# A change to a kernel

A Trainium2 kernel in raw Bass. Each change is traced through the code before it is run; then its result is given, and at the end why.

## The inputs

The reference program's inputs, by name, type and shape:

~~~text
x: float32 [32, 32, 256]
itok_B_1_198: int32 [32]
itok_Bx257_0_4111: int32 [32, 257]
itok_B_37_3939: int32 [32]
L0_cond_weights: float32 [200, 32, 32]
L1_cond_Wq: float32 [256, 256]
L1_cond_Wk: float32 [128, 256]
L1_cond_Wv: float32 [128, 256]
L1_cond_Wo: float32 [256, 256]
L1_cond_q_norm_scale: float32 [32]
L1_cond_k_norm_scale: float32 [32]
L1_cond_k_blocks: float32 [4112, 4, 16, 32]
L1_cond_v_blocks: float32 [4112, 4, 16, 32]
~~~

## The kernel

This version passes the check below. Parts that the changes do not touch are left out, as marked.

~~~python
from contextlib import ExitStack
import numpy as np
import concourse.bass as bass
from concourse import mybir
P = 128
B, C, T = 32, 32, 256
S = 200
H, G, HD = 8, 4, 32
H2 = H // G
BLOCK, WINDOW, NBLK = 16, 128, 257
NPHYS = 16 * NBLK
THETA, EPS = 10000.0, 1e-06
SCALE = 256.0 ** -0.5
QB = P // C
NQ = B // QB
ROWS = B * C
QUAD = 32
MS = WINDOW // BLOCK
EN = 3
PART = 4
NE = EN * B
# ... lines 22 to 28 stand in the diff
BROW = BLOCK * KV
BIG = 8192.0
NOWHERE = 65536.0
# ... lines 32 to 42 left out
def two_pi_parts():
    parts, rest = [], 2 * np.pi
    for _ in range(2):
        scale = 2.0 ** (11 - np.floor(np.log2(rest)))
# ... lines 47 to 87 left out
def constants():
    where, width = const_slices()
    c = np.zeros((P, width), np.float32)
    p = np.arange(P)
# ... lines 92 to 97 stand in the diff
    c[:B, where["pick_j"]] = (np.arange(B)[:, None] // QB == np.arange(NQ)[None, :])
    c[:B, where["pick_b"]] = np.eye(B)
    holds = p % QB == 0
# ... lines 101 to 107 left out
    half = HD // 2
    c[:, where["inv_freq"]] = np.float32(1) / np.float32(THETA) ** (np.arange(half, dtype=np.float32) / half)
    c[:, where["quarter"]] = 0.25
# ... lines 111 to 117 stand in the diff
    c[:, where["unit_t"]] = p[:, None] % C
    c[:, where["ident"]] = np.eye(P)
# ... lines 120 to 126 stand in the diff
    return np.zeros((1, 1), np.float32), np.zeros((1, 1), np.float32)
def build(nc, x, cond, kv_len, tables_len, cond_w, w_qkv, w_o, q_scale, k_scale, kv_rows,
# ... lines 129 to 135 stand in the diff
            return ctx.enter_context(nc.sbuf_tensor(name, shape, dt))
        def sem(name):
            return ctx.enter_context(nc.semaphore(name))
        cst = sb("cst", [P, width - SPREAD_COLS])
        at_cst = {name: slice(w.start - SPREAD_COLS, w.stop - SPREAD_COLS) for name, w in where.items()}
        def const(name, rows=slice(0, P)):
            return cst[rows, at_cst[name]]
# ... lines 143 to 150 left out
        x_sb = sb("x_sb", [P, NQ, T])
        wqkv_sb = sb("wqkv_sb", [P, 2, 512])
        wo_sb = sb("wo_sb", [P, 2, T])
        nscale = sb("nscale", [P, 2, HD])
        wcd = sb("wcd", [P, NQ, C])
# ... lines 156 to 160 left out
        blk_i = sb("blk_i", [P, 3], I32)
        blk_f = sb("blk_f", [P, 3])
        KVm = sb("KVm", [P, 2, BROW])
        KVt = sb("KVt", [P, BROW])
# ... lines 165 to 172 left out
        kvr_f = sb("kvr_f", [P, 2, B])
        follows = sb("follows", [P, NE])
        reach_of = sb("reach_of", [P, 2, B, EN])
        entry_diag = sb("entry_diag", [P, NE])
# ... lines 177 to 180 left out
        idx_rep = sb("idx_rep", [P, 3], I32)
# ... lines 182 to 190 left out
        lo = sb("lo", [P, UNITS])
        hi = sb("hi", [P, UNITS])
        first_key = sb("first_key", [P, UNITS])
        middle = sb("middle", [P, UNITS])
        reach = sb("reach", [P, UNITS])
        mask = sb("mask", [P, UNITS, KEYS], BF16)
        away = mask[:, :, :].bitcast(F16)
        posf = sb("posf", [P, NQ])
        ang = sb("ang", [P, 2, NQ, HD // 2])
# ... lines 200 to 205 left out
        x1 = sb("x1", [P, NQ, T])
        xT = sb("xT", [P, NQ, 2, P])
# ... lines 208 to 211 left out
        warm = sb("warm", [P, 1])
        newkv = sb("newkv", [P, NQ, KV])
        q_cos = xT[:, :, :, :].rearrange("p j f r -> p j (f r)")
        q_sin = sb("q_sin", [P, NQ, H * HD])
# ... lines 216 to 221 stand in the diff
        nmax = sb("nmax", [P, UNITS, G])
        esum = sb("esum", [P, UNITS, G])
        rsum = sb("rsum", [P, UNITS, G])
        Pm = sb("Pm", [P, 3, G, KEYS])
        Pt = sb("Pt", [P, 2, G, 2, 64])
        PT2 = sb("PT2", [P, 2, G, P])
        def reused(t, at, shape):
            flat = t.rearrange("p b h t -> p (b h t)") if len(t.shape) == 4 else t
            n = int(np.prod(shape))
            names = "abc"[:len(shape)]
            return flat[:, at:at + n].rearrange(f"p ({' '.join(names)}) -> p {' '.join(names)}",
                                                **dict(zip(names, shape)))
        PT1 = reused(newkv[:, :, :].rearrange("p j n -> p (j n)"), 0, (2, G, P))
        oT = reused(newkv[:, :, :].rearrange("p j n -> p (j n)"), 2 * G * P, (2, H2, P))
        spread = KT[0:B, 6:10, :].rearrange("p b k -> p (b k)")[:, 0:SPREAD_COLS]
        spread_kv, spread_j, pick_kv = spread[:, 0:3 * P], spread[:, 3 * P:4 * P], spread[:, 4 * P:4 * P + NQ + B]
# ... lines 238 to 245 stand in the diff
        def two_tiles(i):
            return bank[i][:, :].rearrange("p (j n) -> p j n", j=2)
        ps_slots = (bank[4][:, 0:1], bank[5][:, 0:2])
# ... lines 249 to 254 left out
        ps_PT1, ps_PT2 = bank[4], bank[5]
        ps_oT = bank[6][:, 0:2 * P]
        ps_y = bank[7][:, 0:T]
# ... lines 258 to 264 stand in the diff
        slots_done = sem("slots_done")
        slots_ps = sem("slots_ps")
        pos_ps = sem("pos_ps")
# ... lines 268 to 270 left out
        blk_tail_here = sem("blk_tail_here")
        blk_main_here = sem("blk_main_here")
        tails_here = sem("tails_here")
        mains_here = [sem(f"mains_here{h}") for h in range(2)]
        tails_stored = sem("tails_stored")
        new_stored = sem("new_stored")
        tails_again = sem("tails_again")
        mains_again = [sem(f"mains_again{h}") for h in range(2)]
# ... lines 279 to 284 left out
        pos_done = sem("pos_done")
        turns_done = sem("turns_done")
        trig_arg = sem("trig_arg")
        trig_done = sem("trig_done")
# ... lines 289 to 294 stand in the diff
        rows_ps = sem("rows_ps")
        rows_taken = sem("rows_taken")
        idx_rep_done = sem("idx_rep_done")
        idx_dest_done = sem("idx_dest_done")
        xT_ps = sem("xT_ps")
# ... lines 300 to 307 stand in the diff
        tails_zero = sem("tails_zero")
        lengths_taken = sem("lengths_taken")
        kv_ps = sem("kv_ps")
# ... lines 311 to 313 left out
        newk_done = sem("newk_done")
        newv_done = sem("newv_done")
        qp_ps = sem("qp_ps")
# ... lines 317 to 320 left out
        qrow_done = sem("qrow_done")
        x1_ps = sem("x1_ps")
        x1_done = sem("x1_done")
# ... lines 324 to 346 left out
        def half(g):
            return slice(HALF * g, HALF * (g + 1))
        wqkv_rows = w_qkv.rearrange("(k p) n -> p k n", p=P)
# ... lines 350 to 356 stand in the diff
                                                                     SECOND_CONSTS))
        KT_ORDER = (0, 1, 2, 3, 8, 9, 10, 11, 4, 5, 6, 7)
        KT_ACT = KT_ORDER[0::2]
        def key_bank(n):
            return bank[n % 4 + (4 if n >= 8 else 0)]
        def copy_keys(copy, n):
            o = BLOCK // 4 * (n % 4)
            if 4 <= n < 8:
                return copy(KT[:, :, WINDOW:].rearrange("p b (e o) -> p b e o", o=BLOCK)[:, :, :, o:o + 4],
                            key_bank(n)[:, :].rearrange("p (o b e) -> p b e o", o=4, e=PART)[:, :, 0:EN, :])
# ... lines 367 to 372 stand in the diff
            x_rows = x.rearrange("(j p) f -> p j f", p=P)
            sp.dma_start(kv_col[:, :], kv_len.rearrange("(b a) -> b a", a=1)).then_inc(l_kvcol, 16)
# ... lines 375 to 388 stand in the diff
                    sp.wait_ge(mains_here[q // (NQ // 2)], 16)
                    sp.wait_ge(mains_again[q // (NQ // 2)], 16)
                for b in range(QB * q, QB * (q + 1)):
                    at = MS * (b % BH)
# ... lines 393 to 412 stand in the diff
                sp.wait_ge(y_done, q + 1)
                sp.dma_start(out_rows[:, q, :], x1[:, q, :]).then_inc(y_stored, 16)
            sp.wait_ge(y_stored, 16 * NQ)
        @block.gpsimd
        def _(pool):
            def pick(i):
                return bass.IndirectOffsetOnAxis(ap=i, axis=0)
# ... lines 420 to 426 stand in the diff
            pool.wait_ge(tails_zero, 2)
            pool.wait_ge(idx_table_done, 1)
            pool.indirect_dma_start(blk_i[:, 2:3], None, table_cells, pick(idx_table[:, 2:3]),
                                    bounds_check=B * (NBLK + 1) - 1, oob_is_err=False).then_inc(blk_tail_here, 16)
            pool.wait_ge(wsel_zero, 1)
            pool.wait_ge(cond_done, 1)
            pool.indirect_dma_start(wsel, None, cond_w, pick(cond_at[:, 0:1]),
                                    bounds_check=S - 1, oob_is_err=False).then_inc(wsel_here, 16)
            def main_cells(h):
                pool.indirect_dma_start(blk_i[:, h:h + 1], None, table_cells, pick(idx_table[:, h:h + 1]),
                                        bounds_check=B * (NBLK + 1) - 1, oob_is_err=False).then_inc(blk_main_here, 16)
            def mains(h):
                pool.indirect_dma_start(KVm[:, h, :], None, cache_blocks, pick(blk_i[:, h:h + 1]),
                                        bounds_check=NPHYS - 1, oob_is_err=False).then_inc(mains_here[h], 16)
            pool.wait_ge(blk_tail_here, 16)
            pool.indirect_dma_start(KVt[:, :], None, cache_blocks, pick(blk_i[:, 2:3]),
                                    bounds_check=NPHYS - 1, oob_is_err=False).then_inc(tails_here, 16)
# ... lines 444 to 484 stand in the diff
                                        inverse.to_broadcast([P, G, TAIL]), ALU.mult).then_inc(tail_norm_done, 1)
        @block.scalar
        def _(act):
            act.dma_start(cond_col[:, :], cond.rearrange("(b a) -> b a", a=1)).then_inc(l_condcol, 16)
            act.dma_start(cst[:, 0:first - lead], consts[:, lead:first]).then_inc(l_cst1, 16)
            act.dma_start(cst[:, first - lead:after_ident - lead], consts[:, first:after_ident]).then_inc(l_ident, 16)
            act.dma_start(cst[:, after_ident - lead:second - lead], consts[:, after_ident:second]).then_inc(l_cst2, 16)
            act_steps = [0]
            def act_step(ins):
                act_steps[0] += 1
# ... lines 495 to 518 stand in the diff
            nc.scalar.activation(turns[:, :, :, :], turns[:, :, :, :], ACT.Identity, bias=minus
# ... lines 520 to 529 stand in the diff
                                     two_tiles(k)[:, :, 0:G * HD].rearrange("p j (h d) -> p j h d", d=HD),
                                     ACT.Square).then_inc(k_sq_done, 1)
                nc.scalar.copy(newkv[:, 2 * k:2 * k + 2, G * HD:], two_tiles(k)[:, :, G * HD:]
                               ).then_inc(newv_done, 1)
            def key_norms(k):
# ... lines 535 to 588 stand in the diff
                    src = slice(QUAD * i, QUAD * (i + 1))
# ... lines 590 to 595 stand in the diff
            for n in KT_ACT:
                place_keys(n)
            def exps(u):
# ... lines 599 to 606 left out
            def copy_pt2(q):
# ... lines 608 to 610 left out
                nc.scalar.copy(PT2[:, q % 2, :, :].rearrange("p g m -> p (g m)"), ps_PT2[:, :]).then_inc(pt2_done, 1)
            def copy_ot(q):
# ... lines 613 to 615 left out
                nc.scalar.copy(oT[:, q % 2, :, :].rearrange("p h (i t) -> p i h t", i=QB),
                               ps_oT.rearrange("p (i h t) -> p i h t", i=QB, h=H2)).then_inc(ot_done, 1)
# ... lines 618 to 625 left out
        def _(dve):
            steps = [0]
            def step(ins):
                steps[0] += 1
                ins.then_inc(dve_own, 1)
            def sync():
                dve.wait_ge(dve_own, steps[0])
            def link(ins):
                step(ins)
                sync()
# ... lines 636 to 640 left out
            nc.vector.tensor_scalar(kv_picked[:, :], pick_kv, kv_f[:, 0:1], None, ALU.mult).then_inc(slots_done, 1)
# ... lines 642 to 644 left out
            for n, of in enumerate((slice(2, 3), slice(0, 2))):
# ... lines 646 to 650 left out
                if n == 1:
                    nc.vector.tensor_tensor(cond_at[:, :], ps_cond, const("cond_base"), ALU.add).then_inc(cond_done, 1)
            dve.wait_ge(pos_ps, 1)
            nc.vector.tensor_scalar(posf[:, :], ps_pos, const("row_t"), None, ALU.add).then_inc(pos_done, 1)
            step(nc.vector.tensor_copy(kvj_i[:, :], ps_pos))
# ... lines 656 to 661 stand in the diff
            step(nc.vector.tensor_scalar(blk_no[:, 0, :], pos_i[:, :], 4, None, ALU.arith_shift_right))
            link(nc.vector.tensor_scalar(blk_no[:, 1, :], kvj_i[:, :], 4, None, ALU.arith_shift_right))
            link(nc.vector.tensor_scalar(kvr_i[:, 1, :], kvr_i[:, 1, :], 4, None, ALU.arith_shift_right))
# ... lines 665 to 669 left out
            step(nc.vector.tensor_scalar(follows[:, :], const("entry_no"), const("entry"), None, ALU.is_gt))
            step(nc.vector.tensor_scalar(reach_of[:, 0, :, 0], kvr_f[:, 0, :], -1.0, float(BLOCK), ALU.mult, ALU.add))
            step(nc.vector.tensor_copy(reach_of[:, 1, :, 2], kvr_f[:, 0, :]))
            step(nc.vector.tensor_tensor(
# ... lines 674 to 700 stand in the diff
            nc.vector.tensor_tensor(
                wcd[:, :, :], turned[:, 0:C:QB, :],
# ... lines 703 to 708 stand in the diff
            link(nc.vector.tensor_scalar(ang[:, 1, :, :], ang[:, 1, :, :], PI / 2, None, ALU.add))
            nc.vector.tensor_scalar(ang[:, :, :, :], ang[:, :, :, :], PI, -PI, ALU.min, ALU.max).then_inc(trig_arg, 1)
            dve.wait_ge(entry_ps, 1)
# ... lines 712 to 742 left out
            def rotate_keys(k):
                dve.wait_ge(newv_done, k + 1)
                src = two_tiles(k)[:, :, 0:G * HD].rearrange("p j (h d) -> p j h d", d=HD)
                tile, tiles, at = 2 * k, slice(2 * k, 2 * k + 2), k % 2
# ... lines 747 to 751 left out
                nc.vector.tensor_reduce(ssk[:, tiles, :], sqk[:, tiles, :, :], X, ALU.add).then_inc(k_ss_done, 1)
# ... lines 753 to 755 left out
                link(nc.vector.reciprocal(ssk[:, tiles, :], ssk[:, tiles, :]))
                nc.vector.tensor_tensor(
                    newkv[:, tiles, 0:G * HD].rearrange("p j (h d) -> p j h d", d=HD), rk1[:, at, :, :, :],
# ... lines 759 to 764 stand in the diff
                e_hot[:, :, :].rearrange("p (a j) e -> p a j e", a=1).to_broadcast([P, 3, NQ, EN]), ALU.mult
            ).then_inc(rows_taken, 1)
            dve.wait_ge(rows_taken, 1)
# ... lines 768 to 775 left out
            nc.vector.scalar_tensor_tensor(idx_dest[:, :], lost[:, 0, :], -float(BLOCK), dest_f[:, :],
                                           ALU.add, ALU.add).then_inc(idx_dest_done, 1)
# ... lines 778 to 788 left out
            nc.vector.scalar_tensor_tensor(idx_rep[:, 0:2], rep_of[:, :], -1.0, no_rep[:, :],
                                           ALU.add, ALU.add).then_inc(idx_rep_done, 1)
# ... lines 791 to 793 left out
            for k in range(NQ // 2):
                dve.wait_ge(q_sq_done, k + 1)
                src = two_tiles(4 + k).rearrange("p j (h d) -> p j h d", d=HD)
                nc.vector.tensor_tensor(heads(q_cos, k), src, table(cosw, 0, 2 * k, 0, HD, H), ALU.mult
                                        ).then_inc(qrow_done, 1)
                nc.vector.tensor_tensor(heads(q_sin, k)[:, :, :, 0:nh], src[:, :, :, nh:],
                                        table(sinw, 0, 2 * k, 0, nh, H), ALU.mult).then_inc(qrow_done, 1)
                nc.vector.tensor_tensor(heads(q_sin, k)[:, :, :, nh:], src[:, :, :, 0:nh],
                                        table(sinw, 0, 2 * k, nh, nh, H), ALU.mult).then_inc(qrow_done, 1)
            for g in range(2):
                nc.vector.tensor_reduce(ssq[:, half(g), :], sqq[:, half(g), :, :], X, ALU.add).then_inc(q_ss_done, 1)
            for u in range(UNITS):
                dve.wait_ge(away_done, u + 1)
                nc.vector.tensor_scalar(mask[:, u, :], away[:, u, :], reach[:, u:u + 1], MASKED,
                                        ALU.is_gt, ALU.mult).then_inc(mask_done, 1)
            dve.wait_ge(q_rms_done, 2 * QB)
# ... lines 810 to 814 left out
            def masked(u):
                if u == 0:
                    dve.wait_ge(mask_done, UNITS)
# ... lines 818 to 834 left out
            def finish_y(q):
                dve.wait_ge(y_ps, q + 1)
                if q == 0:
                    dve.wait_ge(x1_done, NQ // 2)
                nc.vector.tensor_tensor(x1[:, q, :], ps_y, x1[:, q, :], ALU.add).then_inc(y_done, 1)
# ... lines 840 to 849 left out
        def _(pe):
            def x_columns(k):
                for j in range(2):
                    for f in range(2):
# ... lines 854 to 881 stand in the diff
                last = nc.tensor.matmul(ps_slots[0][:, :] if k == 2 else ps_slots[1][:, k:k + 1],
                                        spread_kv[:, P * k:P * (k + 1)], slot_f[:, :],
                                        start=(k != 1), stop=(k == 2), skip_group_check=True)
                if k == 2:
                    last.then_inc(slots_ps, 1)
# ... lines 887 to 895 left out
            pe.wait_ge(l_x[0], 16)
            x_columns(0)
            x_columns(1)
# ... lines 899 to 944 stand in the diff
                            last = nc.tensor.matmul(bank[4 + k][:, 256 * h + P * j:256 * h + P * (j + 1)],
# ... lines 946 to 958 stand in the diff
                    keys = slice((o + k) * KV, (o + k) * KV + G * HD)
                    if 4 <= n < 8:
                        last = nc.tensor.transpose(key_bank(n)[:, P * k:P * (k + 1)], KVt[:, keys], ident)
                    else:
                        last = nc.tensor.transpose(key_bank(n)[:, P * k:P * (k + 1)], KVm[:, n // 8, keys], ident)
                last.then_inc(kt_ps, 1)
            for n in KT_ORDER:
                if n in (0, 8):
                    pe.wait_ge(mains_here[n // 8], 16)
                    pe.wait_ge(mains_again[n // 8], 16)
                if n < 4:
                    pe.wait_ge(x1_done, n + 1)
                if n >= 8:
                    pe.wait_ge(qt_done, n - 7)
                if n == 4:
                    pe.wait_ge(tails_again, 16)
# ... lines 975 to 979 left out
            def scores(u):
# ... lines 981 to 983 left out
                for par in range(2):
                    b = 2 * u + par
                    for g in range(G):
                        if u >= 1 and par == 0:
                            pe.wait_ge(masked_done, G * (u - 1) + g + 1)
                        rows = slice(QUAD * g, QUAD * (g + 1))
                        last = nc.tensor.matmul(ps_S[g][64 * par:64 * (par + 1), 0:KEYS],
                                                QT[rows, b, :, :].rearrange("p h t -> p (h t)"), KT[rows, b, :],
                                                start=True, stop=True, skip_group_check=True)
                        if par == 1:
                            last.then_inc(s_ps[g], 1)
            def p_columns(u):
# ... lines 996 to 998 left out
                for g in range(G):
                    last = nc.tensor.transpose(ps_PT1[:, P * g:P * (g + 1)], Pm[:, u % 3, g, 0:WINDOW], ident)
                last.then_inc(pt1_ps, 1)
            def p_tail_columns(q):
# ... lines 1003 to 1005 left out
                for g in range(G):
                    last = nc.tensor.transpose(ps_PT2[:, P * g:P * (g + 1)], Pt[:, q % 2, g, :, :].rearrange("p u k -> p (u k)"), ident)
                last.then_inc(pt2_ps, 1)
            def values(u):
                if u % 2 == 0:
                    pe.wait_ge(values_here[u // 2], 16 * QB)
# ... lines 1012 to 1021 left out
                last.then_inc(ot_ps, 1)
            def tail_part(q):
# ... lines 1024 to 1034 left out
                last.then_inc(quad_ps, 1)
# ... lines 1036 to 1066 left out
    mask_left, mask_band = mask_constants()
# ... lines 1068 to 1088 left out
    new_rows = nc.dram_tensor("new_rows", (ROWS, 2 * G * HD), F32, kind="Internal").ap()
# ... lines 1090 to 1093 left out
~~~

## The check

Each version is built for the chip and then run in the instruction-level simulator with its race detector on. The run must end, and the outputs must be finite and agree with the reference within bounds. A version can fail by a data race, a semaphore race, a deadlock, NaN or inf, wrong values, a read of memory that it has not written, or a refusal by the build. The simulator fills memory that was never written with NaN and refuses most reads of bytes that still belong to an earlier tile.

## Change 1, to the kernel above

~~~diff
--- before.py
+++ after.py
@@ -22,7 +22,6 @@
 KEYS = (MS + EN) * BLOCK
 TAIL = EN * BLOCK
 BH = P // MS
-Q_SUMS = 2
 UNITS = B // 2
 HALF = 4
 KV = 2 * G * HD
@@ -92,6 +91,7 @@
     tail_batch, tail_at = p // PART, p % PART
     real = tail_at < EN
     entry = EN * tail_batch + np.minimum(tail_at, EN - 1)
+    place = PART * tail_batch + np.minimum(tail_at, EN - 1)
     batch_at = np.stack([p // MS, BH + p // MS, tail_batch])
     c[:B, where["spread_kv"]] = (np.arange(B)[:, None, None] == batch_at[None]).reshape(B, -1)
     c[:B, where["spread_j"]] = (np.arange(B)[:, None] % QB == p[None, :] // QUAD)
@@ -111,7 +111,7 @@
     c[:, where["magic"]] = (MAGIC, -MAGIC)
     c[:, where["eps"]] = EPS
     c[:, where["eye32"]] = (p[:, None] % C == np.arange(C)[None, :])
-    c[:, where["entry"]] = entry[:, None] + 1
+    c[:, where["entry"]] = place[:, None] + 1
     c[:, where["rep_base"]] = np.where(real, -1.0, BIG)[:, None]
     c[:, where["entry_pick"]] = (entry[:, None] == np.arange(NE)[None, :]) & real[:, None]
     c[:, where["three"]] = np.arange(EN)
@@ -120,7 +120,7 @@
     c[:, where["same_i"]] = (tail_batch[:, None] % QB == p[None, :] // QUAD)
     je = np.arange(NQ * EN)
     c[:, where["pick_je"]] = (tail_batch[:, None] // QB == je[None, :] // EN) & (tail_at[:, None] == je[None, :] % EN)
-    c[:, where["entry_no"]] = np.arange(NE) + 1
+    c[:, where["entry_no"]] = PART * (np.arange(NE) // EN) + np.arange(NE) % EN + 1
     c[:, where["keys"]] = np.arange(KEYS)
     return c
 def mask_constants():
@@ -129,7 +129,7 @@
           consts, mask_left, mask_band, out, new_rows, dyn_mask_dram):
     where, width = const_slices()
     C1, C2, C3 = two_pi_parts()
-    tail_image = nc.dram_tensor("tail_image", (NE, BROW), F32, kind="Internal").ap()
+    tail_image = nc.dram_tensor("tail_image", (P, BROW), F32, kind="Internal").ap()
     tail_values = nc.dram_tensor("tail_values", (B, TAIL, G * HD), F32, kind="Internal").ap()
     with ExitStack() as ctx:
         def sb(name, shape, dt=F32):
@@ -216,6 +216,7 @@
         q_scale_rows = sb("q_scale_rows", [P, UNITS, G])
         V1 = sb("V1", [P, B, G * HD])
         V2 = sb("V2", [P, B, G * HD])
+        bd = V1[:, B - NQ:, :]
         KT = sb("KT", [P, B, KEYS])
         QT = sb("QT", [P, B, H2, C])
         Sm = sb("Sm", [P, 2, G, KEYS])
@@ -238,8 +239,8 @@
         spread_cond = spread[:, 4 * P + NQ + B:]
         wsel = KT[:, 0:6, :].rearrange("p b k -> p (b k)")[:, 0:C * C]
         turned = KT[:, 10:16, :].rearrange("p b k -> p (b k)")[:, 0:C * C].rearrange("c (r d) -> c r d", r=C)
-        kv_plain = KT[:, 16:28, :].rearrange("p b k -> p (b k)")[:, 0:NQ * KV].rearrange("p (j n) -> p j n", j=NQ)
-        q_plain = QT[:, :, :, :].rearrange("p b h t -> p (b h t)").rearrange("p (j n) -> p j n", j=NQ)
+        kv_plain = KT[:, 16:28, :].rearrange("p b k -> p (b k)")[:, 0:QB * KV].rearrange("p (j n) -> p j n", j=QB)
+        x1T = reused(QT[:, :, :, :], 0, (NQ, 2, P))
         sqk = reused(Sm[:, :, :, :], 0, (NQ, G, HD))
         sqq = reused(Pm[:, :, :, :], 0, (NQ, H, HD))
         bank = [ctx.enter_context(nc.psum_tensor(f"bank{i}", [P, 512], F32)) for i in range(8)]
@@ -258,7 +259,6 @@
         l_kvcol, l_spread, l_condcol, l_cst1, l_ident, l_cst2, l_cst3, l_wq, l_wkv, l_wo, l_scale = (
             sem(n) for n in ("l_kvcol", "l_spread", "l_condcol", "l_cst1", "l_ident", "l_cst2", "l_cst3", "l_wq", "l_wkv",
                              "l_wo", "l_scale"))
-        q_sum_done = sem("q_sum_done")
         l_x = [sem(f"l_x{g}") for g in range(2)]
         wsel_here = sem("wsel_here")
         wcd_done = sem("wcd_done")
@@ -289,6 +289,7 @@
         limits_done = sem("limits_done")
         mask_done = sem("mask_done")
         pad_zero = sem("pad_zero")
+        v2_zero = sem("v2_zero")
         diag_done = sem("diag_done")
         entry_ps = sem("entry_ps")
         rows_pick_done = sem("rows_pick_done")
@@ -300,8 +301,10 @@
         xT_done = sem("xT_done")
         kv_plain_ps = sem("kv_plain_ps")
         kv_plain_done = sem("kv_plain_done")
-        q_plain_ps = sem("q_plain_ps")
-        q_plain_done = sem("q_plain_done")
+        x1T_ps = sem("x1T_ps")
+        x1T_done = sem("x1T_done")
+        bd_done = sem("bd_done")
+        ang_done = sem("ang_done")
         wsel_zero = sem("wsel_zero")
         cond_ready = sem("cond_ready")
         cond_done = sem("cond_done")
@@ -350,7 +353,6 @@
         table_cells = tables_len.rearrange("b (n a) -> (b n) a", a=1)
         cache_blocks = kv_rows.rearrange("(n o) f -> n (o f)", o=BLOCK)
         image_rows = tail_image.rearrange("n (o f) -> (n o) f", f=KV)
-        image_entries = tail_image.rearrange("(b e) f -> e b f", e=EN)
         value_entries = tail_values.rearrange("b (e o) d -> e b o d", o=BLOCK)
         sizes = list(CONST_COLS.values())
         lead, first, after_ident, second = (sum(sizes[:n]) for n in (LEAD_CONSTS, FIRST_CONSTS, IDENT_CONSTS,
@@ -367,6 +369,8 @@
             batches = slice(BH * (n // 8), BH * (n // 8 + 1))
             return copy(KT[:, batches, 0:WINDOW].rearrange("p b (s o) -> p b s o", o=BLOCK)[:, :, :, o:o + 4],
                         key_bank(n)[:, :].rearrange("p (o b s) -> p b s o", o=4, s=MS))
+        X1T_ORDER = (2, 3, 0, 1)
+        X1T_BANK = (6, 4, 5, 6)
         block = ctx.enter_context(nc.Block())
         @block.sync
         def _(sp):
@@ -375,14 +379,14 @@
             sp.dma_start(spread, consts[0:B, 0:SPREAD_COLS]).then_inc(l_spread, 16)
             sp.dma_start(x_sb[:, half(0), :], x_rows[:, half(0), :]).then_inc(l_x[0], 16)
             sp.dma_start(wqkv_sb[:, :, H * HD:], wqkv_rows[:, :, H * HD:]).then_inc(l_wkv, 16)
+            sp.dma_start(x_sb[:, half(1), :], x_rows[:, half(1), :]).then_inc(l_x[1], 16)
+            sp.wait_ge(blk_tail_here, 16)
             sp.dma_start(nscale[:, 1, :], every_partition(k_scale, HD)).then_inc(l_scale, 16)
             sp.dma_start(nscale[:, 0, :], every_partition(q_scale, HD)).then_inc(l_scale, 16)
-            sp.dma_start(x_sb[:, half(1), :], x_rows[:, half(1), :]).then_inc(l_x[1], 16)
             sp.dma_start(wqkv_sb[:, :, 0:H * HD], wqkv_rows[:, :, 0:H * HD]).then_inc(l_wq, 16)
             sp.dma_start(cst[:, second - lead:], consts[:, second:]).then_inc(l_cst3, 16)
             sp.wait_ge(tails_here, 16)
-            for e in range(EN):
-                sp.dma_start(image_entries[e], KVt[e::PART, :]).then_inc(tails_stored, 16)
+            sp.dma_start(tail_image[:, :], KVt[:, :]).then_inc(tails_stored, 16)
             sp.dma_start(wo_sb[:, :, :], w_o.rearrange("(k p) n -> p k n", p=P)).then_inc(l_wo, 16)
             def place_values(q):
                 if q % (NQ // 2) == 0:
@@ -393,20 +397,21 @@
                     sp.dma_start(V1[:, b, :],
                                  KVm[at:at + MS, b // BH, :].rearrange("s (o f) -> s o f", f=KV)[:, :, G * HD:]
                                  ).then_inc(values_here[q], 16)
-            place_values(0)
-            place_values(1)
             sp.wait_ge(tails_again, 16)
             for e in range(EN):
                 sp.dma_start(value_entries[e], KVt[e::PART, :].rearrange("p (o f) -> p o f", f=KV)[:, :, G * HD:]
                              ).then_inc(tail_values_stored, 16)
+            place_values(0)
             sp.wait_ge(tail_values_stored, 16 * EN)
-            sp.wait_ge(pad_zero, 2)
+            sp.wait_ge(v2_zero, 2)
             for odd in range(2):
                 for par in range(2):
                     sp.dma_start(V2[64 * odd:64 * odd + TAIL, 2 * odd + par::QB, :],
                                  tail_values[2 * odd + par::QB].rearrange("q k d -> k q d")
                                  ).then_inc(tail_values_here, 16)
-            for q in range(2, NQ):
+            for q in range(1, NQ):
+                if q == 3 * NQ // 4:
+                    sp.wait_ge(x1_ps, NQ // 2)
                 place_values(q)
             out_rows = out.rearrange("(j p) f -> p j f", p=P)
             for q in range(NQ):
@@ -420,7 +425,7 @@
             nc.gpsimd.memset(wsel, 0.0).then_inc(wsel_zero, 1)
             nc.gpsimd.memset(blk_i[:, 2:3], int(BIG)).then_inc(tails_zero, 1)
             nc.gpsimd.memset(ones[:, :], 1.0).then_inc(ones_done, 1)
-            nc.gpsimd.memset(KVt[:, :].rearrange("p (o f) -> p o f", f=KV)[:, :, 0:G * HD], 0.0).then_inc(tails_zero, 1)
+            nc.gpsimd.memset(KVt[:, :], 0.0).then_inc(tails_zero, 1)
             nc.gpsimd.memset(reach_of[:, 0, :, 0:2], float(BLOCK)).then_inc(ones_done, 1)
             nc.gpsimd.memset(reach_of[:, 0, :, 2], 0.0).then_inc(ones_done, 1)
             nc.gpsimd.memset(reach_of[:, 1, :, :], 0.0).then_inc(ones_done, 1)
@@ -444,41 +449,34 @@
             pool.wait_ge(idx_table_done, 2)
             main_cells(0)
             main_cells(1)
-            nc.gpsimd.memset(Pt[:, :, :, :, :].rearrange("p s g u k -> p (s g u k)"), 0.0).then_inc(pad_zero, 1)
             pool.wait_ge(blk_main_here, 32)
             pool.wait_ge(tails_here, 16)
             for h in range(2):
                 mains(h)
-            pool.wait_ge(tails_stored, 16 * EN)
+            nc.gpsimd.memset(Pt[:, :, :, :, :].rearrange("p s g u k -> p (s g u k)"), 0.0).then_inc(pad_zero, 1)
+            pool.wait_ge(tails_stored, 16)
             pool.wait_ge(idx_dest_done, 1)
             for j in range(NQ):
                 if j % 2 == 0:
                     pool.wait_ge(newk_done, j // 2 + 1)
                     pool.wait_ge(newv_done, j // 2 + 1)
                 pool.indirect_dma_start(image_rows, pick(idx_dest[:, j:j + 1]), newkv[:, j, :], None,
-                                        bounds_check=NE * BLOCK - 1, oob_is_err=False).then_inc(new_stored, 16)
-            for k in range(Q_SUMS):
-                pool.wait_ge(qrow_done, 3 * (k + 1))
-                tiles = slice(2 * k, 2 * k + 2)
-                nc.gpsimd.tensor_tensor(q_cos[:, tiles, :], q_cos[:, tiles, :], q_sin[:, tiles, :], ALU.add
-                                        ).then_inc(q_sum_done, 1)
+                                        bounds_check=P * BLOCK - 1, oob_is_err=False).then_inc(new_stored, 16)
             pool.wait_ge(new_stored, 16 * NQ)
             pool.wait_ge(idx_rep_done, 1)
-            pool.wait_ge(mains_here[0], 16)
-            pool.indirect_dma_start(KVm[:, 0, :], None, tail_image, pick(idx_rep[:, 0:1]),
-                                    bounds_check=NE - 1, oob_is_err=False).then_inc(mains_again[0], 16)
-            pool.wait_ge(mains_here[1], 16)
-            pool.indirect_dma_start(KVm[:, 1, :], None, tail_image, pick(idx_rep[:, 1:2]),
-                                    bounds_check=NE - 1, oob_is_err=False).then_inc(mains_again[1], 16)
             pool.indirect_dma_start(KVt[:, :], None, tail_image, pick(idx_rep[:, 2:3]),
-                                    bounds_check=NE - 1, oob_is_err=False).then_inc(tails_again, 16)
+                                    bounds_check=P - 1, oob_is_err=False).then_inc(tails_again, 16)
+            for h in range(2):
+                pool.wait_ge(mains_here[h], 16)
+                pool.indirect_dma_start(KVm[:, h, :], None, tail_image, pick(idx_rep[:, h:h + 1]),
+                                        bounds_check=P - 1, oob_is_err=False).then_inc(mains_again[h], 16)
             for u in range(UNITS):
                 pool.wait_ge(rsum_done, u + 1)
                 inverse = rsum[:, u, :].rearrange("p (g a) -> p g a", a=1)
                 nc.gpsimd.tensor_tensor(Pm[:, u % 3, :, 0:WINDOW], Pm[:, u % 3, :, 0:WINDOW],
                                         inverse.to_broadcast([P, G, WINDOW]), ALU.mult).then_inc(norm_done, 1)
                 if u == 0:
-                    pool.wait_ge(pad_zero, 2)
+                    pool.wait_ge(pad_zero, 1)
                 if u >= 4 and u % 2 == 0:
                     pool.wait_ge(pt2_ps, u // 2 - 1)
                 nc.gpsimd.tensor_tensor(Pt[:, u // 2 % 2, :, u % 2, 0:TAIL], Pm[:, u % 3, :, WINDOW:],
@@ -495,24 +493,24 @@
                 ins.then_inc(act_own, 1)
             def act_sync():
                 act.wait_ge(act_own, act_steps[0])
-            nc.scalar.memzero(V2[:, :, :].rearrange("p b d -> p (b d)")).then_inc(pad_zero, 1)
+            act_step(nc.scalar.memzero(bd.rearrange("p j r -> p (j r)")))
+            def clear_values(h):
+                rows = slice(B // 2 * h, B // 2 * (h + 1))
+                nc.scalar.memzero(V2[:, rows, :].rearrange("p b d -> p (b d)")).then_inc(v2_zero, 1)
+            clear_values(0)
             def place_xT(k):
                 act.wait_ge(xT_ps, k + 1)
                 nc.scalar.copy(xT[:, 2 * k:2 * k + 2, :, :].rearrange("p j f r -> p (j f r)"), bank[k][:, :]
                                ).then_inc(xT_done, 1)
             act.wait_ge(l_cst1, 16)
             plus, minus = (const("magic")[:, k:k + 1] for k in range(2))
-            act.wait_ge(pos_done, 1)
-            for j in range(NQ):
-                act_step(nc.scalar.activation(
-                    ang[:, :, j, :],
-                    const("inv_freq").rearrange("p (k f) -> p k f", k=1).to_broadcast([P, 2, HD // 2]),
-                    ACT.Copy, scale=posf[:, j:j + 1]))
+            nc.scalar.activation(warm[:, :], const("quarter"), ACT.Sin)
             place_xT(0)
-            act_sync()
+            act.wait_ge(ang_done, 1)
             act_step(nc.scalar.activation(turns[:, 1, :, :], ang[:, 1, :, :], ACT.Identity, scale=INV_2PI,
                                           bias=const("quarter")))
             act_step(nc.scalar.activation(turns[:, 0, :, :], ang[:, 0, :, :], ACT.Copy, scale=INV_2PI))
+            place_xT(1)
             act_sync()
             act_step(nc.scalar.activation(turns[:, :, :, :], turns[:, :, :, :], ACT.Identity, bias=plus))
             act_sync()
@@ -520,10 +518,17 @@
                                  ).then_inc(turns_done, 1)
             def place_kv(k):
                 act.wait_ge(kv_plain_ps, k + 1)
-                nc.scalar.copy(kv_plain[:, 2 * k:2 * k + 2, :], two_tiles(4 + k % 3)).then_inc(kv_plain_done, 1)
-            def place_q(k):
-                act.wait_ge(q_plain_ps, k + 1)
-                nc.scalar.copy(q_plain[:, 2 * k:2 * k + 2, :], two_tiles(4 + k)).then_inc(q_plain_done, 1)
+                nc.scalar.copy(kv_plain[:, 2 * k:2 * k + 2, :], two_tiles(4 + k)).then_inc(kv_plain_done, 1)
+            def spread_weights():
+                act.wait_ge(wcd_done, 1)
+                for i in range(QB):
+                    rows = slice(QUAD * i, QUAD * (i + 1))
+                    nc.scalar.copy(bd[rows, :, rows], wcd[rows, :, :]).then_inc(bd_done, 1)
+            def place_x1T(n):
+                k = X1T_ORDER[n]
+                act.wait_ge(x1T_ps, n + 1)
+                nc.scalar.copy(x1T[:, 2 * k:2 * k + 2, :, :].rearrange("p j f r -> p (j f r)"), bank[X1T_BANK[n]][:, :]
+                               ).then_inc(x1T_done, 1)
             def split_kv(k):
                 act.wait_ge(kv_ps, k + 1)
                 nc.scalar.activation(sqk[:, 2 * k:2 * k + 2, :, :],
@@ -535,54 +540,53 @@
                 act.wait_ge(k_ss_done, k + 1)
                 nc.scalar.activation(ssk[:, 2 * k:2 * k + 2, :], ssk[:, 2 * k:2 * k + 2, :], ACT.Sqrt,
                                      bias=const("eps"), scale=1.0 / HD).then_inc(k_rms_done, 1)
-            place_xT(1)
             place_kv(0)
+            place_kv(1)
+            spread_weights()
+            split_kv(0)
+            split_kv(1)
             act.wait_ge(trig_arg, 1)
             nc.scalar.activation(trig[:, :, :, :], ang[:, :, :, :], ACT.Sin).then_inc(trig_done, 1)
+            place_x1T(0)
+            place_x1T(1)
             nc.scalar.activation(warm[:, :], const("eps"), ACT.Sqrt)
-            place_kv(1)
-            split_kv(0)
-            place_xT(2)
-            place_xT(3)
-            split_kv(1)
-            act.wait_ge(limits_done, 2)
-            act.wait_ge(l_cst3, 16)
             def distances(units):
                 for u in units:
                     nc.scalar.activation(away[:, u, :], const("keys"), ACT.Abs, bias=middle[:, u:u + 1]
                                          ).then_inc(away_done, 1)
-            place_kv(2)
-            key_norms(0)
-            place_kv(3)
-            split_kv(2)
-            key_norms(1)
-            split_kv(3)
-            distances(range(0, 3))
-            key_norms(2)
-            place_q(0)
-            distances(range(3, 6))
-            key_norms(3)
-            place_q(1)
             def q_squares(k):
                 act.wait_ge(qp_ps, k + 1)
                 nc.scalar.activation(sqq[:, 2 * k:2 * k + 2, :, :],
                                      two_tiles(4 + k).rearrange("p j (h d) -> p j h d", d=HD),
                                      ACT.Square).then_inc(q_sq_done, 1)
+            split_kv(2)
+            act.wait_ge(limits_done, 2)
+            act.wait_ge(l_cst3, 16)
+            distances(range(0, 3))
+            split_kv(3)
+            key_norms(0)
+            place_x1T(2)
+            place_x1T(3)
+            key_norms(1)
+            distances(range(3, 6))
             q_squares(0)
-            place_q(2)
+            key_norms(2)
+            distances(range(6, 8))
             q_squares(1)
-            place_q(3)
+            key_norms(3)
             q_squares(2)
-            distances(range(6, 9))
+            distances(range(8, 12))
             q_squares(3)
-            distances(range(9, UNITS))
+            distances(range(12, UNITS))
+            clear_values(1)
+            for k in range(NQ // 2):
+                act.wait_ge(x1_ps, k + 1)
+                nc.scalar.copy(x1[:, 2 * k:2 * k + 2, :].rearrange("p j f -> p (j f)"), bank[k][:, :]
+                               ).then_inc(x1_done, 1)
             for k in range(NQ // 2):
                 act.wait_ge(qt_ps, k + 1)
                 nc.scalar.copy(QT[:, 8 * k:8 * (k + 1), :, :],
                                bank[4 + k][:, :].rearrange("p (h b t) -> p b h t", h=H2, b=8)).then_inc(qt_done, 1)
-                act.wait_ge(x1_ps, k + 1)
-                nc.scalar.copy(x1[:, 2 * k:2 * k + 2, :].rearrange("p j f -> p (j f)"), bank[k][:, :]
-                               ).then_inc(x1_done, 1)
             act.wait_ge(q_ss_done, 2)
             for i in range(QB):
                 for h in range(H2):
@@ -590,6 +594,7 @@
                     to = slice(64 * (i % 2) + QUAD * h, 64 * (i % 2) + QUAD * (h + 1))
                     nc.scalar.activation(q_scale_rows[to, i // 2:UNITS:2, :], ssq[src, :, G * h:G * (h + 1)],
                                          ACT.Sqrt, bias=const("eps", src), scale=1.0 / HD).then_inc(q_rms_done, 1)
+            nc.scalar.activation(warm[:, :], const("eps"), ACT.Exp)
             def place_keys(n):
                 act.wait_ge(kt_ps, KT_ORDER.index(n) + 1)
                 copy_keys(nc.scalar.copy, n).then_inc(kt_act, 1)
@@ -656,6 +661,11 @@
             nc.vector.tensor_copy(kvr_i[:, 1, :], ps_kv).then_inc(lengths_taken, 1)
             dve.wait_ge(lengths_taken, 1)
             dve.wait_ge(pos_done, 1)
+            nc.vector.tensor_tensor(
+                ang[:, :, :, :], const("inv_freq").rearrange("p (k j f) -> p k j f", k=1, j=1).to_broadcast(
+                    [P, 2, NQ, HD // 2]),
+                posf[:, :].rearrange("p (k j f) -> p k j f", k=1, f=1).to_broadcast([P, 2, NQ, HD // 2]), ALU.mult
+            ).then_inc(ang_done, 1)
             link(nc.vector.tensor_copy(pos_i[:, :], posf[:, :]))
             step(nc.vector.tensor_scalar(kvr_i[:, 0, :], kvr_i[:, 1, :], BLOCK - 1, None, ALU.bitwise_and))
             step(nc.vector.tensor_scalar(off_i[:, :], pos_i[:, :], BLOCK - 1, None, ALU.bitwise_and))
@@ -674,27 +684,14 @@
                 e_hot[:, :, :], own_e[:, :].rearrange("p (j a) -> p j a", a=1).to_broadcast([P, NQ, EN]),
                 const("three").rearrange("p (a e) -> p a e", a=1).to_broadcast([P, NQ, EN]), ALU.is_equal))
             sync()
+            dve.wait_ge(blk_tail_here, 16)
+            link(nc.vector.tensor_copy(blk_f[:, 2:3], blk_i[:, 2:3]))
+            nc.vector.tensor_scalar(entry_diag[:, :], const("entry_pick"), blk_f[:, 2:3], None,
+                                    ALU.mult).then_inc(diag_done, 1)
             step(nc.vector.tensor_tensor(
                 reach_of[:, :, :, :].rearrange("p w b e -> p w (b e)"),
                 reach_of[:, :, :, :].rearrange("p w b e -> p w (b e)"),
                 follows[:, :].rearrange("p (a n) -> p a n", a=1).to_broadcast([P, 2, NE]), ALU.mult))
-            for par in range(2):
-                rows = slice(64 * par, 64 * (par + 1))
-                step(nc.vector.tensor_scalar(lo[rows, :], kvr_f[rows, 0, par:B:2], const("unit_t", rows), 1.0,
-                                             ALU.add, ALU.add))
-                step(nc.vector.tensor_scalar(first_key[rows, :], kvr_f[rows, 1, par:B:2], -float(BLOCK),
-                                             float(WINDOW), ALU.mult, ALU.add))
-            sync()
-            step(nc.vector.tensor_scalar(hi[:, :], lo[:, :], float(WINDOW - 1), None, ALU.add))
-            link(nc.vector.tensor_tensor(lo[:, :], lo[:, :], first_key[:, :], ALU.max))
-            step(nc.vector.tensor_tensor(middle[:, :], hi[:, :], lo[:, :], ALU.add))
-            link(nc.vector.tensor_tensor(reach[:, :], hi[:, :], lo[:, :], ALU.subtract))
-            nc.vector.tensor_scalar(middle[:, :], middle[:, :], -0.5, None, ALU.mult).then_inc(limits_done, 1)
-            nc.vector.tensor_scalar(reach[:, :], reach[:, :], 0.5, 0.25, ALU.mult, ALU.add).then_inc(limits_done, 1)
-            dve.wait_ge(blk_tail_here, 16)
-            link(nc.vector.tensor_copy(blk_f[:, 2:3], blk_i[:, 2:3]))
-            nc.vector.tensor_scalar(entry_diag[:, :], const("entry_pick"), blk_f[:, 2:3], None,
-                                    ALU.mult).then_inc(diag_done, 1)
             dve.wait_ge(wsel_here, 16)
             link(nc.vector.transpose(turned.rearrange("c r d -> c d r"),
                                      wsel.rearrange("r (c d) -> r d c", c=C)))
@@ -703,6 +700,7 @@
                 const("eye32").rearrange("p (a d) -> p a d", a=1).to_broadcast([P, NQ, C]), ALU.add
             ).then_inc(wcd_done, 1)
             dve.wait_ge(turns_done, 1)
+            dve.wait_ge(ang_done, 1)
             for part in (C1, C2, C3):
                 link(nc.vector.scalar_tensor_tensor(ang[:, :, :, :], turns[:, :, :, :], -part, ang[:, :, :, :],
                                                     ALU.mult, ALU.add))
@@ -759,6 +757,19 @@
                     ssk[:, tiles, :].rearrange("p j (h a) -> p j h a", a=1).to_broadcast([P, 2, G, HD]), ALU.mult
                 ).then_inc(newk_done, 1)
             rotation_tables(1)
+            for par in range(2):
+                rows = slice(64 * par, 64 * (par + 1))
+                step(nc.vector.tensor_scalar(lo[rows, :], kvr_f[rows, 0, par:B:2], const("unit_t", rows), 1.0,
+                                             ALU.add, ALU.add))
+                step(nc.vector.tensor_scalar(first_key[rows, :], kvr_f[rows, 1, par:B:2], -float(BLOCK),
+                                             float(WINDOW), ALU.mult, ALU.add))
+            sync()
+            step(nc.vector.tensor_scalar(hi[:, :], lo[:, :], float(WINDOW - 1), None, ALU.add))
+            link(nc.vector.tensor_tensor(lo[:, :], lo[:, :], first_key[:, :], ALU.max))
+            step(nc.vector.tensor_tensor(middle[:, :], hi[:, :], lo[:, :], ALU.add))
+            link(nc.vector.tensor_tensor(reach[:, :], hi[:, :], lo[:, :], ALU.subtract))
+            nc.vector.tensor_scalar(middle[:, :], middle[:, :], -0.5, None, ALU.mult).then_inc(limits_done, 1)
+            nc.vector.tensor_scalar(reach[:, :], reach[:, :], 0.5, 0.25, ALU.mult, ALU.add).then_inc(limits_done, 1)
             dve.wait_ge(rows_ps, 1)
             nc.vector.tensor_tensor(
                 own_sel[:, :, :, :], ps_rows.rearrange("p (w j e) -> p w j e", w=3, e=EN),
@@ -854,28 +865,36 @@
                         last = nc.tensor.transpose(two_tiles(k)[:, j, P * f:P * (f + 1)],
                                                    x_sb[:, 2 * k + j, P * f:P * (f + 1)], ident)
                 last.then_inc(xT_ps, 1)
-            def project(k, to, columns, done):
+            def project(k, from_, to, columns, done):
                 for j in range(2):
                     for f in range(2):
-                        last = nc.tensor.matmul(to[:, j, :], xT[:, 2 * k + j, f, :], wqkv_sb[:, f, columns],
+                        last = nc.tensor.matmul(to[:, j, :], from_[:, 2 * k + j, f, :], wqkv_sb[:, f, columns],
                                                 start=(f == 0), stop=(f == 1))
                 last.then_inc(done, 1)
+            def project_plain(k):
+                pe.wait_ge(xT_done, k + 1)
+                project(k, xT, two_tiles(4 + k), slice(H * HD, 512), kv_plain_ps)
+            def mixed_columns(n):
+                k = X1T_ORDER[n]
+                for j in range(2):
+                    for f in range(2):
+                        last = nc.tensor.matmul(two_tiles(X1T_BANK[n])[:, j, P * f:P * (f + 1)],
+                                                x_sb[:, 2 * k + j, P * f:P * (f + 1)], bd[:, 2 * k + j, :],
+                                                start=True, stop=True)
+                last.then_inc(x1T_ps, 1)
             def project_kv(k):
+                pe.wait_ge(x1T_done, X1T_ORDER.index(k) + 1)
+                project(k, x1T, two_tiles(k), slice(H * HD, 512), kv_ps)
+            def mix_kv(k):
+                pe.wait_ge(kv_plain_done, k + 1)
                 pe.wait_ge(xT_done, k + 1)
-                if k == 3:
-                    pe.wait_ge(kv_plain_done, 1)
-                project(k, two_tiles(4 + k % 3), slice(H * HD, 512), kv_plain_ps)
-            def mix(k, to, plain, done):
                 for j in range(2):
                     for i in range(QB):
                         rows = slice(QUAD * i, QUAD * (i + 1))
-                        last = nc.tensor.matmul(to[rows, j, :], wcd[rows, 2 * k + j, :], plain[rows, 2 * k + j, :],
-                                                start=True, stop=True, skip_group_check=True)
-                last.then_inc(done, 1)
-            def mix_kv(k):
-                pe.wait_ge(kv_plain_done, k + 1)
-                pe.wait_ge(xT_done, k + 1)
-                mix(k, two_tiles(k), kv_plain, kv_ps)
+                        last = nc.tensor.matmul(two_tiles(k)[rows, j, :], wcd[rows, 2 * k + j, :],
+                                                kv_plain[rows, 2 * k + j, :], start=True, stop=True,
+                                                skip_group_check=True)
+                last.then_inc(kv_ps, 1)
             pe.wait_ge(l_spread, 16)
             pe.wait_ge(slots_done, 1)
             for n, k in enumerate((2, 0, 1)):
@@ -899,46 +918,48 @@
             pe.wait_ge(l_wkv, 16)
             pe.wait_ge(idx_table_done, 2)
             pe.wait_ge(cond_done, 1)
-            project_kv(0)
+            project_plain(0)
             pe.wait_ge(diag_done, 1)
             nc.tensor.matmul(ps_entry, ones[:, :], entry_diag[:, :], start=True, stop=True).then_inc(entry_ps, 1)
-            project_kv(1)
+            project_plain(1)
             pe.wait_ge(wcd_done, 1)
             mix_kv(0)
+            mix_kv(1)
+            pe.wait_ge(bd_done, QB)
             pe.wait_ge(l_x[1], 16)
-            x_columns(2)
-            x_columns(3)
-            mix_kv(1)
+            pe.wait_ge(lengths_taken, 1)
+            mixed_columns(0)
+            mixed_columns(1)
             pe.wait_ge(rows_pick_done, 1)
             pe.wait_ge(entry_taken, 1)
             nc.tensor.matmul(ps_rows, const("same_i"), row_pick[:, :, :].rearrange("p w n -> p (w n)"),
                              start=True, stop=True, skip_group_check=True).then_inc(rows_ps, 1)
-            pe.wait_ge(lengths_taken, 1)
             project_kv(2)
             project_kv(3)
-            mix_kv(2)
-            mix_kv(3)
+            mixed_columns(2)
+            mixed_columns(3)
             def project_q(k):
-                project(k, two_tiles(4 + k), slice(0, H * HD), q_plain_ps)
-            def mix_q(k):
-                pe.wait_ge(q_plain_done, k + 1)
-                mix(k, two_tiles(4 + k), q_plain, qp_ps)
+                if k < 2:
+                    pe.wait_ge(x1T_done, X1T_ORDER.index(k) + 1)
+                project(k, x1T, two_tiles(4 + k), slice(0, H * HD), qp_ps)
             pe.wait_ge(l_wq, 16)
-            pe.wait_ge(kv_plain_done, 4)
             project_q(0)
             project_q(1)
-            mix_q(0)
             project_q(2)
-            mix_q(1)
             pe.wait_ge(rows_taken, 1)
             project_q(3)
-            mix_q(2)
-            mix_q(3)
+            def x1_rows(k):
+                pe.wait_ge(newv_done, k + 1)
+                pe.wait_ge(newk_done, k + 1)
+                for j in range(2):
+                    last = nc.tensor.matmul(two_tiles(k)[:, j, :], bd[:, 2 * k + j, :], x_sb[:, 2 * k + j, :],
+                                            start=True, stop=True, skip_group_check=True)
+                last.then_inc(x1_ps, 1)
+            for k in range(NQ // 2):
+                x1_rows(k)
             def q_columns(k):
                 pe.wait_ge(qrow_done, 3 * (k + 1))
-                if k < Q_SUMS:
-                    pe.wait_ge(q_sum_done, k + 1)
-                parts = (q_cos,) if k < Q_SUMS else (q_cos, q_sin)
+                parts = (q_cos, q_sin)
                 for h in range(H2):
                     for j in range(2):
                         for part in parts:
@@ -946,13 +967,8 @@
                                                     part[:, 2 * k + j, P * h:P * (h + 1)], ident,
                                                     start=(part is q_cos), stop=(part is parts[-1]))
                 last.then_inc(qt_ps, 1)
-            def x1_rows(k):
-                pe.wait_ge(newv_done, k + 1)
-                pe.wait_ge(newk_done, k + 1)
-                mix(k, two_tiles(k), x_sb, x1_ps)
             for k in range(NQ // 2):
                 q_columns(k)
-                x1_rows(k)
             def k_columns(n):
                 o = 4 * (n % 4)
                 for k in range(4):
~~~

### Trace

1. Hunks in order.
 - Constants: `Q_SUMS` goes. `entry` becomes `place + 1`, and `entry_no` becomes `PART * (n // EN) + n % EN + 1`.
 - `tail_image` grows from 96 to 128 rows.
 - `bd = V1[:, B - NQ:, :]` is new; `kv_plain` shrinks to 4 tiles; `x1T` takes the place of `q_plain` in `QT`.
 - Semaphores: `v2_zero`, `x1T_ps`, `x1T_done`, `bd_done`, `ang_done` come in; `q_sum_done` and the two `q_plain` ones go.
 - SP: loads reordered behind `blk_tail_here`, one store of `KVt`, `place_values` moved, a wait on `x1_ps` at q=6.
 - Pool: full `KVt` memset, Pt memset moved, q sums removed, tail re-gather first.
 - ACT: `bd` zeroed and filled, `V2` cleared in halves, angles removed, order rewritten.
 - DVE: angles added, limits moved later.
 - PE: x mixed before the projection, for K/V pairs 2 and 3 and for all of Q.

2. Entry numbering. Partition p = 4b+e holds entry (b,e); for e<3 `place` = 4b+e = p. The store `tail_image[:, :] <- KVt[:, :]` puts partition p in row p, so the row equals the place. Column n = 3b+e of `entry_no` gives 4b+e+1, the same map: n=0 gives 1, n=50 (b=16, e=2) gives 67, n=95 gives 127. The map is increasing, so `follows` keeps every truth value. `image_rows` has 128·16 = 2048 rows, and the bound is `P * BLOCK - 1` = 2047. The unprinted arithmetic of `rep_of` and `dest_f` cannot be checked in full; the printed "-1" and "-BLOCK" ends fit place+1.

3. Does the full store read unwritten bytes? Partitions with e=3 carry index 8192, out of bounds, so the gather skips them. `memset(KVt[:, :], 0.0)` now covers every column, with `wait_ge(tails_zero, 2)` before the gathers. SP stores after `tails_here`, so all of `KVt` is written.

4. `tails_stored` now totals 16 from one DMA, and Pool waits 16, which is completion of all parts. Pool's re-gather into `KVt` comes after that wait and after `new_stored`. SP reads `KVt` for `value_entries` after `tails_again`. Moving the tail gather ahead of the mains needs only `idx_rep_done`, which was already the one wait for all three columns.

5. `bd` in V1. Columns 24..31 are V1's batches 24..31. Writers: memzero by `act_step`, then four copies after `wcd_done`. Is memzero ordered before the copies? `act_sync()` in the turns sequence waits on all steps so far, the memzero included, before `spread_weights`. PE waits `bd_done` = 4. Last readers are `x1_rows`. `place_values(q)` writes batches 4q..4q+3: q=5 stops at 23, and q=6 begins at 24 behind `sp.wait_ge(x1_ps, NQ // 2)`. PE completes matmuls in program order, as the Trainium skill states, so x1_ps=4 covers `mixed_columns` too.

6. Algebra. `mixed_columns` gives out[f,r] = sum over p of x[p,f]·bd[p,r]. With `bd[rows, j, rows] = wcd[rows, j, :]`, this is the transpose of the old `mix`. `place_x1T` copies columns j·256 + f·128 + r into `(j f r)`, and `project` uses it as the stationary operand. `x1_rows` gives sum over p of bd[p,r]·x[p,f], as before. x1T has 8·2·128 = 2048 elements per partition, QT 32·2·32 = 2048.

7. x1T order (2,3,0,1). project_kv(2) waits x1T_done 1, and (3) waits 2. project_q(0) waits 3, (1) waits 4, and (2),(3) run after that. ACT overwrites QT only after `qt_ps`, behind all projections on PE.

8. PSUM banks.
 - Plain 0 and 1 use banks 4 and 5; mix_kv(0) and (1) wait `kv_plain_done` 1 and 2, so both banks are read out.
 - mixed(0) uses bank 6, mixed(1) bank 4, mixed(2) bank 5. mixed(3) returns to bank 6, after project_kv(2) waited x1T_done 1.
 - project_q(0), bank 4: x1T_done 2 already held. project_q(1), bank 5: 3 held. project_q(2), bank 6: 4 held. project_q(3), bank 7: `rows_taken`.
 - project_kv(2),(3) use banks 2 and 3, with more waits ahead of them than the old `x_columns(2)`.

9. Could `ps_entry` or `ps_kv` sit in bank 6 when mixed(0) writes it before the `entry_taken` wait? The assignments are left out. `lengths_taken`, once placed before project_kv(2), the first projection into bank 6, is now placed before mixed(0). `entry_taken` stands in front of the `ps_rows` matmul, and `rows_taken` in front of bank 7, which points to bank 7 for both. A small risk remains.

10. Banks 0 to 3 for `x1_rows(k)`: `newv_done` and `newk_done` at k+1 cover both readers of bank k. k_columns(0..3) wait `x1_done`, and 8..11 wait `qt_done`. q_columns(k) waits qrow_done 3(k+1), and DVE's rows waited `q_sq_done`, so bank 4+k is free. With the sums gone, both parts accumulate for each k; each group finishes before the next start clears the bank's bits.

11. `xT` only holds tiles 0..3 now. Readers are project_plain(0),(1). q_cos overwrites xT after `q_sq_done`, which descends from later PE work.

12. Angles. DVE waits `pos_done`, multiplies [P,2,8,16] from two broadcast SBUF operands starting in one quadrant, and increments `ang_done`. ACT waits it before turns; DVE waits it again before the three reductions. `inv_freq` lies within `l_cst1`, since that was the only load of constants ACT itself waited for before using it; DVE's own constant waits are left out, though `row_t` and `cond_base` were already read there.

13. Moved limits. The `reach_of` step is now synced by the next `link`, on the cumulative `dve_own`. `limits_done` is reached after `rotation_tables(1)`, which needs trig and `l_scale`. ACT issues trig before waiting limits_done 2, so no circle. Of the loads on SP and ACT, SP's `blk_tail_here` wait needs only kv_len, cond, spread and constants, all issued earlier.

14. Deadlock walk. ACT: place_kv 0,1 → `wcd_done` → split 0,1 → trig → x1T 0,1 → split 2 → limits → split 3 → key_norms(0) → x1T 2,3. PE: plain 0,1 → mix 0,1 → `bd_done` → mixed 0,1 → rows → kv 2,3 → mixed 2,3 → q. key_norms(0) needs DVE past `rows_ps`, which PE issues before kv 2. All four splits precede the norms, and ACT takes the norms in ascending order, so DVE's rotations in ascending order can proceed.

15. V2. Two clears reach v2_zero=2; SP waits 2 before the tail DMAs. ACT's second clear depends on nothing SP does after that wait. `pad_zero` now reaches 1 and Pool waits 1; no other printed wait on it remains.

16. `warm` is written three times by ACT, in order and read by no printed line. Could early x1 copies touch shared scratch? `x1` is its own `sb`, and no printed alias uses it.

17. Weighing. No printed line gives a race, cycle or wrong index. The riskiest new access is V1's DMA over `bd`, closed by `sp.wait_ge(x1_ps, NQ // 2)`. What remains is the unprinted banks and index arithmetic. The forecast is a pass.

Verdict before the run: it passes the check (chance of passing: 84 in 100).

### Result

The version passed the check. It also gave the right result on a Trainium2 chip.

## Why change 1 passed

A near version produced NaN or inf:

~~~text
NonfiniteError: KVt has 65536 nan elements, 12.5%
~~~

From that version to this one:

~~~diff
--- before.py
+++ after.py
@@ -125,7 +125,7 @@
     return c
 def mask_constants():
-    return np.zeros((BLOCK, 2 * B * G * HD), np.float32), np.zeros((1, 1), np.float32)
+    return np.zeros((1, 1), np.float32), np.zeros((1, 1), np.float32)
 def build(nc, x, cond, kv_len, tables_len, cond_w, w_qkv, w_o, q_scale, k_scale, kv_rows,
-          consts, zero_rows, mask_band, out, new_rows, dyn_mask_dram):
+          consts, mask_left, mask_band, out, new_rows, dyn_mask_dram):
     where, width = const_slices()
     C1, C2, C3 = two_pi_parts()
@@ -290,5 +290,5 @@
         mask_done = sem("mask_done")
         pad_zero = sem("pad_zero")
-        pad_stored = sem("pad_stored")
+        v2_zero = sem("v2_zero")
         diag_done = sem("diag_done")
         entry_ps = sem("entry_ps")
@@ -389,7 +389,4 @@
             sp.dma_start(tail_image[:, :], KVt[:, :]).then_inc(tails_stored, 16)
             sp.dma_start(wo_sb[:, :, :], w_o.rearrange("(k p) n -> p k n", p=P)).then_inc(l_wo, 16)
-            pad = zero_rows.bitcast(F32).rearrange("k (b d) -> k b d", b=B)
-            for odd in range(2):
-                sp.dma_start(V2[64 * odd + TAIL:64 * (odd + 1), :, :], pad).then_inc(pad_stored, 16)
             def place_values(q):
                 if q % (NQ // 2) == 0:
@@ -407,4 +404,5 @@
             place_values(0)
             sp.wait_ge(tail_values_stored, 16 * EN)
+            sp.wait_ge(v2_zero, 2)
             for odd in range(2):
                 for par in range(2):
@@ -428,5 +426,5 @@
             nc.gpsimd.memset(blk_i[:, 2:3], int(BIG)).then_inc(tails_zero, 1)
             nc.gpsimd.memset(ones[:, :], 1.0).then_inc(ones_done, 1)
-            nc.gpsimd.memset(KVt[:, :].rearrange("p (o f) -> p o f", f=KV)[:, :, 0:G * HD], 0.0).then_inc(tails_zero, 1)
+            nc.gpsimd.memset(KVt[:, :], 0.0).then_inc(tails_zero, 1)
             nc.gpsimd.memset(reach_of[:, 0, :, 0:2], float(BLOCK)).then_inc(ones_done, 1)
             nc.gpsimd.memset(reach_of[:, 0, :, 2], 0.0).then_inc(ones_done, 1)
@@ -497,4 +495,8 @@
                 act.wait_ge(act_own, act_steps[0])
             act_step(nc.scalar.memzero(bd.rearrange("p j r -> p (j r)")))
+            def clear_values(h):
+                rows = slice(B // 2 * h, B // 2 * (h + 1))
+                nc.scalar.memzero(V2[:, rows, :].rearrange("p b d -> p (b d)")).then_inc(v2_zero, 1)
+            clear_values(0)
             def place_xT(k):
                 act.wait_ge(xT_ps, k + 1)
@@ -577,4 +579,5 @@
             q_squares(3)
             distances(range(12, UNITS))
+            clear_values(1)
             for k in range(NQ // 2):
                 act.wait_ge(x1_ps, k + 1)
~~~

The easiest place to break was the new single store `sp.dma_start(tail_image[:, :], KVt[:, :])`. It reads all 128 partitions, while the earlier kernel stored `KVt[e::PART, :]` for e below `EN`, and so never touched every fourth partition.

Those partitions keep the out-of-range index `int(BIG)` = 8192 against the bound `NPHYS - 1` = 4111. The gather skips them, so only the memset writes them. `nc.gpsimd.memset(KVt[:, :], 0.0)` covers each row whole, Pool waits `tails_zero` at 2 before the gathers, and SP waits `tails_here`.

The near version cleared only `[:, :, 0:G * HD]`, the key half. The 32 skipped partitions then hold 16 x 128 unwritten value elements each: 32 x 2048 = 65536, which is 12.5% of 128 x 4096. That is exactly the message's count, so the store of `KVt` is likely the read that tripped it.

The deciding rule is the check's: memory never written holds NaN. The padding rows of `tail_image` appear to be read by no later gather, since `place` and `entry_no` number only the rows 4b+e with e below `EN`. Whether the near version's values would be right on the chip was not run.

The trace in hindsight. The forecast was right. Step 3 decided it: it asked whether the full store reads unwritten bytes and closed that with the memset of every column, which is what the near version lacks. 

Step 3's skipped partitions rested on index lines left out; the near version's count of exactly 32 x 2048 supports them. Step 2's unprinted arithmetic and step 9's guess that `ps_entry` and `ps_kv` do not conflict with bank 6 are settled for this build by the clean run.

To carry over. When a store over selected partitions becomes one store over the whole tile, check that the rows it used to skip are written in every column, not only in the columns an earlier reader needed.
